# A change to a kernel

A Trainium2 kernel in raw Bass. Each change is traced through the code before it is run; then its result is given, and at the end why.

## The inputs

From the reference program:

~~~python
kernel_name = 'mk_cond_resid_d1_seqx_r2_b7dd5e'
_drawn_inputs = setup_inputs
def setup_inputs(seed: int=0):
    np.random.seed(seed)
    _w = jnp.asarray
    def _rec_inputs():
        import jax
        import jax.numpy as jnp
        _rk = jax.random.key(seed)
        x = -0.000125 + 0.9999 * jax.random.normal(jax.random.fold_in(_rk, 1), (32, 128, 2048), jnp.float32)
        _lenS = 128 - jax.random.randint(jax.random.fold_in(_rk, 7), (32,), 0, max(1, 128 // 4) + 1, jnp.int32)
        _lenS2 = 128 - jax.random.randint(jax.random.fold_in(_rk, 8), (32,), 0, max(1, 128 // 4) + 1, jnp.int32)
        itok_B_6_15 = jax.random.randint(jax.random.fold_in(_rk, 11), (32,), 6, 16, jnp.int32)
        return (x, itok_B_6_15)
    x, itok_B_6_15 = _rec_inputs()
    def _L0_cond_setup():
        import jax, jax.numpy as jnp
        import numpy as np
        B, S, D_IN, D_OUT = (4, 1024, 2048, 2048)
        RANK, MAX_LORAS = (16, 32)
        key = jax.random.key(seed)
        ks = jax.random.split(key, 6)
        x = jax.random.normal(ks[0], (B, S, D_IN), dtype=jnp.float32)
        adapter_ids = jax.random.randint(ks[1], (B,), 0, MAX_LORAS)
        base_weight = jax.random.normal(ks[2], (D_OUT, D_IN), dtype=jnp.float32) * D_IN ** (-0.5)
        base_bias = jax.random.normal(ks[3], (D_OUT,), dtype=jnp.float32) * 0.01
        lora_A_w = jax.random.normal(ks[4], (MAX_LORAS, RANK, D_IN), dtype=jnp.float32) * D_IN ** (-0.5)
        lora_B_w = jax.random.normal(ks[5], (MAX_LORAS, D_OUT, RANK), dtype=jnp.float32) * RANK ** (-0.5)
        return {'x': x, 'adapter_ids': adapter_ids, 'base_weight': base_weight, 'base_bias': base_bias, 'lora_A_w': lora_A_w, 'lora_B_w': lora_B_w}
    _L0_cond_all = _L0_cond_setup()
    _L0_cond_in = {k: v for k, v in _L0_cond_all.items() if k in ('base_weight', 'base_bias', 'lora_A_w', 'lora_B_w')}
    del _L0_cond_all
    return {'x': x, 'itok_B_6_15': itok_B_6_15, 'L0_cond_base_weight': _L0_cond_in['base_weight'], 'L0_cond_base_bias': _L0_cond_in['base_bias'], 'L0_cond_lora_A_w': _L0_cond_in['lora_A_w'], 'L0_cond_lora_B_w': _L0_cond_in['lora_B_w']}
def setup_inputs(seed=0):
    import zlib
    import numpy as np
    out = dict(_drawn_inputs(seed))
    spreads = {}
    factors = {'L0_cond_base_bias': 8.0}
    for name, (base, spread) in spreads.items():
        noise = np.random.default_rng([zlib.crc32(name.encode()), seed]).standard_normal(out[name].shape)
        drawn = base * np.exp(spread * noise) if base else spread * noise
        out[name] = jnp.asarray(drawn.astype(out[name].dtype))
    for name, factor in factors.items():
        out[name] = (out[name] * factor).astype(out[name].dtype)
    return out
~~~

## The kernel

This version passes the check below. Parts that the changes do not touch are left out, as marked.

~~~python
from collections import namedtuple
from contextlib import ExitStack
import numpy as np
import concourse.bass as bass
from concourse import mybir
from concourse.alu_op_type import AluOpType as ALU
P = 128
SEQS = 32
ROWS = 128
D_IN = 2048
D_OUT = 2048
RANK = 16
ADAPTERS = 32
CHUNKS = D_IN // P
KC = CHUNKS // 2
HALF = D_OUT // 2
BANK = 512
TILES = SEQS // 2
PAIRS = TILES // 2
PEELED = PAIRS - 2
SLOTS = 12
AHEAD = SLOTS - KC
AC = 2 * RANK
HI_AT = (RANK, AC + HALF)
LO_AT = (0, AC + HALF + RANK)
WIDE = AC + HALF + AC
BANKS_A = 3
COLS_A = (HALF + AC) // BANKS_A
H_BANK = (0, BANKS_A - 1)
H_AT = (0, COLS_A - AC)
DMA = 16
P1, P2, P6, P5, P4, P7, P3 = PHASES = range(7)
H_PHASES = (P1, P2, P5, P4)
LORA_PHASES = (P2, P4, P7, P3)
H_ENDS = (P2, P4)
SUM_PHASES = (P6, P7)
S1, S2 = 0, 1
MAIN = {P1: (0, 0), P2: (0, 1), P6: (1, 0), P5: S1, P4: (1, 1), P7: (0, 0)}
MORE = {P6: ((1, 1), (0, 0)), P7: ((1, 0),)}
MORE_AT = {P6: ((2, 4), (3, 4)), P7: ((3,), (5,))}
# ... lines 41 to 47 stand in the diff
INNER = (("a11", X11, (0, 0)), ("s2", Y, 0), ("a12", X11, (1, 0)), ("s1", Z, 1), ("s3", V, 3), ("a22", W21, 2),
         ("s4", U, (1, 1)))
M = len(INNER)
HC = KC // 2
UNITS = 2 * M
UNIT_LOAD = {2: 0, 3: 1, 4: 2, 5: 3, 6: 4, 7: 5, 8: 6, 10: 7, 12: 8, 14: 9}
UNIT_SPLIT = {t + 1: u for t, u in UNIT_LOAD.items()}
INNER_PREP = {8: 8, 11: 9}
INNER_PREP_AT = (6, 3, 5)
DIAGONAL = ((0, 0), (1, 1))
FIRST_CHUNKS = [(j, k) for k in range(5) for j in range(2)] + [(j, k) for j in range(2) for k in range(5, KC)]
PIECES = (None,) + tuple((half, q) for half in range(2) for q in range(4))
PIECE_IN = {P1: range(5), P4: range(5, 9)}
PIECE_AT = (3, 5)
PIECE_LOAD = {(P1, 1): 0, (P1, 3): 1, (P1, 6): 2, (P1, 9): 3, (P1, 12): 4,
              (P4, 0): 5, (P4, 2): 6, (P4, 4): 7, (P4, 6): 8}
PIECE_SPLIT = {(ph, t + 1): n for (ph, t), n in PIECE_LOAD.items()}
COLS_B = 3 * RANK + 2
TURN_AFTER, LORA_AFTER = 1, 2
Tile = namedtuple("Tile", "ph i j")
def after(tile, d):
    at = tile.j + d
    i, j = tile.i + at // 2, at % 2
    if isinstance(i, int) and not 0 <= i < PAIRS:
        return Tile(tile.ph + i // PAIRS, i % PAIRS, j)
    return Tile(tile.ph, i, j)
def row(tile):
    return 2 * tile.i + tile.j
def place(tile):
    return TILES * tile.ph + row(tile)
def nth(tile, phases):
    return TILES * phases.index(tile.ph) + row(tile)
def is_first(tile):
    return isinstance(tile.i, int) and tile.i == 0 and tile.j == 0
def is_last(tile):
    return isinstance(tile.i, int) and tile.i == PAIRS - 1 and tile.j == 1
def sums_by(tile):
    before = TILES * sum(len(MORE[ph]) for ph in SUM_PHASES if ph < tile.ph)
    return before + len(MORE.get(tile.ph, ())) * (row(tile) if tile.ph in SUM_PHASES else 0)
def loads_before(ph):
    n = [0] * BUFFERS
    for q in range(ph):
        n[0] += PAIRS
        n[1] += PAIRS
        if q == P1:
            for b, times in zip(PREP_AT, (2, 1, 1)):
# ... lines 94 to 104 left out
def stores_before(ph):
    n = [0] * BUFFERS
    for q in range(ph):
        if q == P1:
            for b, times in zip(PREP_AT, (2, 1, 1)):
                n[b] += times * KC
        if q == P4:
            for b, times in zip(INNER_PREP_AT, (2, 1, 1)):
                n[b] += times * len(INNER_PREP)
        if q == P6:
            for b in (0, 1, 2, 3):
                n[b] += PAIRS
        if q in (P2, P5, P7):
            for j in range(2):
                for b in OUT_AT[q][j]:
                    n[b] += PAIRS
    return n
LOADS = [loads_before(ph) for ph in PHASES]
STORES = [stores_before(ph) for ph in PHASES]
def pieces(ph, j):
    if ph not in H_PHASES:
        return [(o, 0, BANK, o * BANK) for o in range(2)]
    found, out = [], 0
    for o in range(BANKS_A):
        low = AC if (j == 0 and o == 0) else 0
        n = COLS_A - AC if o == H_BANK[j] else COLS_A
        found.append((o, low, n, out))
        out += n
    return found
def slot(ph, k):
    return (KC * ph + k) % SLOTS
def slot_runs(ph):
    first = slot(ph, 0)
    n = min(KC, SLOTS - first)
    return [(first, 0, n)] + ([(0, n, KC - n)] if n < KC else [])
def prep_at(tile):
    if tile.ph == P4:
# ... lines 142 to 149 stand in the diff
    m = n - KC
    loads = [LOADS[P4][b] for b in INNER_PREP_AT]
    stores = [STORES[P4][b] for b in INNER_PREP_AT]
    return (INNER_PREP_AT, (loads[0] + len(PIECE_IN[P4]) + 2 * m, loads[1] + m, loads[2] + m),
            (stores[0] + 2 * m, stores[1] + m, stores[2] + m))
def unit_diags(u):
    before = sum(INNER[v // 2][2] in DIAGONAL for v in range(u + 1))
    return KC + 2 * KC + 4 * len(INNER_PREP) + 2 * before
def lora_kernel(nc, xT, wT, bias, aT, bT, ids, w_sums, q_sums, s_sums, u4, bias_rows, b_stacks, out):
    f32, f32r = mybir.dt.float32, mybir.dt.float32r
    COPY = mybir.ActivationFunctionType.Copy
    ctx = ExitStack()
    with ctx:
        slab_at = (nc.sbuf_base + 31) // 32 * 32
        SLAB = (nc.sbuf_usable_end - slab_at) // 32 * 32
        ctx.enter_context(nc.sbuf_tensor("slab", [P, SLAB], mybir.dt.uint8))
        spot = [slab_at]
        def at(name, shape, dt, offset=None):
            o = spot[0] if offset is None else offset
            if offset is None:
                spot[0] += 4 * int(np.prod(shape[1:]))
                assert spot[0] <= slab_at + SLAB, spot[0] - slab_at - SLAB
            return nc.alloc_sbuf_tensor_at(name, shape, dt, offset=o)
        w_hi = at("w_hi", [P, SLOTS, WIDE], f32r)
        w_raw_at = spot[0]
        w_lo = at("w_lo", [P, SLOTS, HALF], f32r)
        w_raw = at("w_raw", [P, SLOTS, HALF], f32, offset=w_raw_at)
        x_hi = at("x_hi", [P, 2, KC, ROWS], f32r)
        x_lo = at("x_lo", [P, 2, KC, ROWS], f32r)
# ... lines 179 to 183 left out
        a_raw = at("a_raw", [P, 2, CHUNKS, RANK], f32)
        h_part = at("h_part", [P, TILES * AC], f32)
        h_keep = at("h_keep", [P, SEQS * RANK], f32)
        h_sum = at("h_sum", [P, AC], f32)
# ... lines 188 to 192 left out
        acc = [ctx.enter_context(nc.psum_tensor(f"acc{j}", [P, BANKS_A, BANK], f32)) for j in range(2)]
        turned = ctx.enter_context(nc.psum_tensor("turned", [P, BANK], f32))
        def sem(name):
            return ctx.enter_context(nc.semaphore(name))
# ... lines 197 to 199 left out
        pool_out = [sem(f"pool_out{b}") for b in range(BUFFERS)]
# ... lines 201 to 212 left out
        w_lo_done = sem("w_lo_done")
# ... lines 214 to 252 left out
        def unit_hi(u):
            if 4 <= u < 10:
                return keep_r[:, 2 * (u - 4) * HALF:(2 * (u - 4) + 1) * HALF]
            return w_hi[:, unit_slot(u), AC:AC + HALF]
# ... lines 257 to 260 left out
        def unit_lo(u):
            return keep_r[:, (2 * (u - 4) + 1) * HALF:(2 * (u - 4) + 2) * HALF] if 4 <= u < 10 else w_lo[:, unit_slot(u)]
# ... lines 263 to 274 left out
        def temp(n):
            return keep[:, 12 * HALF + n * BANK:12 * HALF + (n + 1) * BANK]
        IN1, IN2, IN3, IN4, M1, U2, U4, M7 = (temp(n) for n in range(8))
        def operand(p, name):
            half = slice(0, BANK) if name[-1] == "1" else slice(BANK, HALF)
# ... lines 280 to 282 left out
        def part_of(xs, g):
            q = g % 4
            return xs[:, q // 2, HC * (q % 2):HC * (q % 2) + HC]
# ... lines 286 to 289 left out
        def bank(where):
            return acc[where[0]][:, where[1]]
        def x_count(tile):
            return place(tile) - 1
        def used_up(ph, k):
            return (TILES * ph + TILES - 1) * (KC - AHEAD) + k + 1
        def seq_of(tile, rows):
            return rows * TILES + row(tile)
        def h_at(tile):
            return (seq_of(tile, 1 if tile.ph in (P4, P7) else 0)) * RANK
        def whole_of(tile):
            if tile.ph in LORA_PHASES:
                return lora_done, nth(tile, LORA_PHASES) + 1
            return summed, place(tile) + 1
        def piece_to(n, part):
            return piece_of(n, b_stack[:, part] if n < 5 else pool[:, PIECE_AT[part]].bitcast(f32r))
# ... lines 306 to 308 left out
        def _(sp):
            def adapter_of(seq):
                return sp.value_load(ids_sb[0:1, bass.ds(seq, 1)], min_val=0, max_val=ADAPTERS - 1)
            def block_of(tile, which):
                if which in (S1, S2):
                    return s_sums[which, bass.ds(row(tile), 1)].rearrange("o p (k r) -> o p k r", k=KC)
                rows, half = which
                return xT[bass.ds(seq_of(tile, rows), 1), :, half * KC:(half + 1) * KC]
            def load_x(tile):
                ph, i, j = tile
                if place(tile) < 4:
# ... lines 320 to 322 left out
                if ph in (P6, P5) and STORES[ph][j] + (i if ph == P6 else 0):
                    sp.wait_ge(pool_out[j], DMA * (STORES[ph][j] + (i if ph == P6 else 0)))
                if ph == P5:
                    b = MORE_AT[P6][j][0]
                    sp.wait_ge(pool_out[b], DMA * (STORES[P6][b] + i + 1))
# ... lines 328 to 330 left out
                for n, (which, b) in enumerate(zip(MORE[ph], MORE_AT[ph][j])):
                    stored = STORES[ph][b] + (i if ph == P6 and n == 0 else 0)
                    if stored:
                        sp.wait_ge(pool_out[b], DMA * stored)
# ... lines 335 to 337 left out
                    read = sums_by(tile) - (0 if ph == P6 else 1)
                    if read > 0 and not (ph == P6 and n == 0):
# ... lines 340 to 342 left out
            def store_sums(tile):
                _, i, j = tile
                for n, b in enumerate((MORE_AT[P6][j][0], j)):
                    sp.wait_ge(x_summed, sums_by(tile) + n + 1)
                    sp.dma_start(s_sums[n, bass.ds(row(tile), 1)], pool[:, b]).then_inc(pool_out[b], DMA)
            def load_a(tile):
                n = nth(tile, H_PHASES)
                adapter = adapter_of(seq_of(tile, 0 if tile.ph in (P1, P2) else 1))
                if not (isinstance(n, int) and n < 2):
# ... lines 352 to 354 left out
                else:
                    half = 1 if tile.ph == P2 else 0
                    sp.dma_start(a_raw[:, tile.j, 0:KC],
                                 aT[bass.ds(adapter, 1), :, half * KC:(half + 1) * KC]).then_inc(a_in[tile.j], DMA)
            def load_b(tile):
                ph, i, j = tile
                n = nth(tile, LORA_PHASES)
                adapter = adapter_of(seq_of(tile, 0 if ph in (P2, P3) else 1))
                if n == 0:
                    sp.wait_ge(bias_spread, 2 * DMA)
                if i == 0 and ph == P2:
# ... lines 366 to 370 left out
                half = 0 if ph in (P2, P4) else 1
# ... lines 372 to 382 left out
            def store_piece(n):
                sp.wait_ge(piece_split, n + 1)
                if n == 0:
                    for part in range(2):
                        sp.dma_start(bias_rows[part], piece_to(n, part).bitcast(f32)).then_inc(piece_out, DMA)
                    return
                half, q = PIECES[n]
                for first, part in ((0, 0), (RANK, 0), (2 * RANK, 1)):
                    sp.dma_start(b_stacks[8 * q:8 * q + 8, half, first:first + RANK],
                                 piece_to(n, part).bitcast(f32)).then_inc(piece_out, DMA)
            def spread_bias():
                sp.wait_ge(piece_out, 2 * DMA)
                for half in range(2):
                    rows = bias_rows[:, half * KC:(half + 1) * KC].rearrange("q p n -> q (p n)")
                    sp.dma_start(b_stacks[:, half, 3 * RANK:COLS_B],
                                 rows.rearrange("(o q) n -> o q n", o=1).to_broadcast([ADAPTERS, 2, HALF])
                                 ).then_inc(bias_spread, DMA)
            def load_out(tile):
                ph, i, j = tile
                if ph != P7:
                    return
                b = OUT_AT[ph][j][0]
                sp.wait_ge(pool_out[b], DMA * (STORES[ph][b] + i))
                sp.dma_start(pool[:, b], u4[bass.ds(row(tile), 1)]).then_inc(pool_in[b], DMA)
            def store(tile):
                ph, i, j = tile
                if ph not in (P2, P5, P7):
                    return
                t = row(tile)
                sp.wait_ge(acc_read, place(tile) + 1)
                wheres = {P2: [out[bass.ds(t, 1), :, 0:HALF]],
                          P5: [u4[bass.ds(t, 1)]],
                          P7: [out[bass.ds(TILES + t, 1), :, HALF:]]}[ph]
                for b, where in zip(OUT_AT[ph][j], wheres):
                    sp.dma_start(where, pool[:, b]).then_inc(pool_out[b], DMA)
                if ph == P7:
                    sp.dma_start(out[bass.ds(TILES + t, 1), :, 0:HALF],
                                 keep[:, bass.ds(t * HALF, HALF)]).then_inc(keep_out, DMA)
            def load_w(ph, k):
                if ph == P1:
                    what = wT[0, k]
# ... lines 424 to 434 stand in the diff
                        sp.wait_ge(summed, TILES * (ph - 1))
                load_w(ph, k)
            def load_w_rest(ph):
                for k in range(AHEAD, KC):
                    sp.wait_ge(chunk_used, used_up(ph - 1, k - AHEAD))
                    load_w(ph, k)
            def quadrant(unit, rows, columns):
                k = KC + HC * rows + 2 * unit
                return wT[1, k:k + 2, :, columns * BANK:(columns + 1) * BANK].rearrange("k p n -> p k n")
            def two_chunks(what):
                return what.rearrange("p (k n) -> p k n", k=2)
            def prep_load(n):
                at, _, out_count = prep_place(n)
                if n == KC:
                    sp.wait_ge(piece_split, len(PIECES))
                    sp.wait_ge(piece_out, DMA * (2 + 3 * 8))
                for b, count in zip(at, out_count):
                    if count:
                        sp.wait_ge(pool_out[b], DMA * count)
                if n < KC:
                    whats = (wT[0, n], wT[1, n], wT[1, KC + n])
                else:
                    whats = [quadrant(n - KC, *q) for q in ((0, 0), (0, 1), (1, 1))]
                for b, what in zip(at, whats):
                    to = pool[:, b] if n < KC else two_chunks(pool[:, b])
                    sp.dma_start(to, what).then_inc(pool_in[b], DMA)
            def prep_store(n):
                at = prep_place(n)[0]
                sp.wait_ge(w_summed, 4 * n + 3)
                for b, which in zip(at, (1, 3, 0)):
                    to = w_sums[which, n] if n < KC else q_sums[which, n - KC]
                    sp.dma_start(to, pool[:, b]).then_inc(pool_out[b], DMA)
            def prep_load_last(n):
                at, _, out_count = prep_place(n)
                a = at[0]
                sp.wait_ge(pool_out[a], DMA * (out_count[0] + 1))
                if n < KC:
                    sp.dma_start(pool[:, a], wT[0, KC + n]).then_inc(pool_in[a], DMA)
                else:
                    sp.dma_start(two_chunks(pool[:, a]), quadrant(n - KC, 1, 0)).then_inc(pool_in[a], DMA)
            def prep_store_last(n):
                a = prep_place(n)[0][0]
                sp.wait_ge(w_summed, 4 * n + 4)
                to = w_sums[2, n] if n < KC else q_sums[2, n - KC]
                sp.dma_start(to, pool[:, a]).then_inc(pool_out[a], DMA)
            def load_unit(u):
                if u == 0:
                    for b in INNER_PREP_AT:
                        sp.wait_ge(pool_out[b], DMA * STORES[P7][b])
# ... lines 484 to 490 left out
                if isinstance(what, int):
# ... lines 492 to 494 left out
            def load_a_block(p, s):
                if p == 0:
                    sp.wait_ge(x_lo_done, x_count(Tile(P7, PAIRS - 1, s)))
                elif p == 1 and s == 0:
                    sp.wait_ge(pool_out[6], DMA * STORES[P3][6])
# ... lines 500 to 511 left out
            def load_u_block(p, s):
                if p == 0 and s == 0:
                    sp.wait_ge(pool_out[2], DMA * STORES[P3][2])
# ... lines 515 to 526 left out
            def pairs():
                load_pair_b(0, 0)
                load_a_block(1, 0)
                load_u_block(0, 0)
                load_u_block(0, 1)
                load_a_block(1, 1)
                for s in range(2):
                    load_s_block(1, s)
                store(Tile(P7, PAIRS - 1, 1))
                load_pair_b(0, 1)
                for s in range(2):
                    load_u_block(1, s)
                for p in range(PAIRS):
                    if p + 1 < PAIRS:
                        load_pair_b(p + 1, 0)
                    if p + 2 < PAIRS:
                        for s in range(2):
                            load_a_block(p + 2, s)
                            load_s_block(p + 2, s)
                    store_pair(p, 1)
                    if p + 1 < PAIRS:
                        load_pair_b(p + 1, 1)
                    store_pair(p, 0)
                    if p + 2 < PAIRS:
                        for s in range(2):
                            load_u_block(p + 2, s)
            def step(tile):
                ph, i, j = tile
                one, two = after(tile, 1), after(tile, 2)
                if two.ph < P3:
# ... lines 557 to 562 stand in the diff
                load_out(tile)
                if ph == P7 and row(tile) in UNIT_LOAD:
                    load_unit(UNIT_LOAD[row(tile)])
                if ph == P7 and is_last(tile):
                    for u in range(10, UNITS):
                        load_unit(u)
# ... lines 569 to 579 stand in the diff
                    load_w_rest(one.ph)
                if one.ph == P6:
                    store_sums(one)
                if place(tile):
# ... lines 584 to 595 stand in the diff
                s = slice(2 * g, 2 * g + 2)
                sp.dma_start(x_raw(j)[:, s], xT[j, :, s]).then_inc(first_in[j][g], DMA)
            sp.dma_start(ids_sb[:], ids).then_inc(ids_in, DMA)
            first_group(0, 0)
            load_w(P1, 0)
            sp.wait_ge(ids_in, DMA)
            load_a(Tile(P1, 0, 0))
            first_group(1, 0)
            load_w(P1, 1)
            load_a(Tile(P1, 0, 1))
            for g in range(1, 4):
                first_group(0, g)
                first_group(1, g)
                load_w(P1, 2 * g)
                load_w(P1, 2 * g + 1)
            for i in range(PAIRS):
                for j in range(2):
                    step(Tile(P1, i, j))
            for ph in PHASES[P2:P3]:
                for i in range(PAIRS):
                    for j in range(2):
                        step(Tile(ph, i, j))
            pairs()
            sp.wait_ge(keep_out, DMA * TILES)
            for b in range(BUFFERS):
                if STORES[P3][b]:
                    sp.wait_ge(pool_out[b], DMA * STORES[P3][b])
            for b in range(4):
                sp.wait_ge(u_block_out[b], DMA * PAIRS // 2)
        @block.scalar
        def _(act):
            def x_high(tile):
# ... lines 628 to 632 left out
                act.wait_ge(summed, place(tile) - 1)
                nc.scalar.activation(x_hi[:, j], x_raw(j), COPY).then_inc(x_hi_done, 1)
            def w_high(ph, k):
                s = slot(ph, k)
# ... lines 637 to 640 left out
                nc.scalar.activation(w_hi[:, s, AC:AC + HALF], w_raw[:, s], COPY).then_inc(w_hi_done, 1)
            def a_high(tile):
                ph, i, j = tile
                n = nth(tile, H_PHASES)
                if ph == P4:
                    act.wait_ge(a_taken, row(tile) + 1)
                else:
                    act.wait_ge(a_in[j], DMA * (PAIRS * H_PHASES.index(ph) + i + 1))
                if not (isinstance(n, int) and n < 2):
                    act.wait_ge(summed, place(tile) - 1)
                runs = slot_runs(ph)
                for s, k, m in runs:
                    did = nc.scalar.activation(w_hi[:, s:s + m, HI_AT[j]:HI_AT[j] + RANK], a_raw[:, j, k:k + m], COPY)
                did.then_inc(a_hi_done, 1)
            def piece_high(n):
# ... lines 656 to 658 left out
                if n == PIECE_IN[P4][0]:
                    for b in PIECE_AT:
                        act.wait_ge(pool_out[b], DMA * STORES[P4][b])
                nc.scalar.activation(piece_to(n, 0), piece_of(n, pool[:, B_AT]),
                                     COPY).then_inc(piece_hi_done, 1)
            def h_high(tile):
                n = nth(tile, LORA_PHASES)
                if tile.ph in H_ENDS:
                    act.wait_ge(h_summed, TILES * H_ENDS.index(tile.ph) + row(tile) + 1)
# ... lines 668 to 671 left out
                h = h_keep[:, bass.ds(h_at(tile), RANK)].rearrange("p (c r) -> p c r", c=1)
                nc.scalar.activation(h_cols[:, 0:AC + AC].rearrange("p (c r) -> p c r", c=2)[:, :, 0:RANK],
                                     h.to_broadcast([P, 2, RANK]), COPY).then_inc(h_hi_done, 1)
            def h_out(tile):
                n = nth(tile, LORA_PHASES)
# ... lines 677 to 680 left out
            def step(tile):
                ph, i, j = tile
                back, one = after(tile, -1), after(tile, 1)
                if place(tile) and back.ph in H_ENDS:
                    h_high(back)
                if one.ph == P6 and back.ph == P2:
                    h_out(back)
                if one.ph < P3:
                    x_high(one)
                    if one.ph in H_PHASES:
                        a_high(one)
                if place(tile) and back.ph in LORA_PHASES and not (one.ph == P6 and back.ph == P2):
                    h_out(back)
                if is_first(tile) and place(tile):
# ... lines 695 to 698 left out
                if ph == P7 and row(tile) in UNIT_SPLIT:
                    unit_high(UNIT_SPLIT[row(tile)])
                if (ph, row(tile)) in PIECE_SPLIT:
                    piece_high(PIECE_SPLIT[ph, row(tile)])
                if i >= PEELED and ph + 1 < P3:
                    w_high(ph + 1, row(tile) - 2 * PEELED)
# ... lines 705 to 715 left out
            def part_high(g):
                p, o = divmod(g, M)
# ... lines 718 to 728 left out
                nc.scalar.activation(part_of(x_hi, g), operand(p, name), COPY).then_inc(part_hi_done, 1)
# ... lines 730 to 744 left out
            def pair_h_high(p, s):
# ... lines 746 to 748 left out
                at = pair_row(p, s) * RANK
                h = h_keep[:, at:at + RANK].rearrange("p (c r) -> p c r", c=1)
                nc.scalar.activation(h_cols[:, 0:AC + AC].rearrange("p (c r) -> p c r", c=2)[:, :, 0:RANK],
                                     h.to_broadcast([P, 2, RANK]), COPY).then_inc(h_hi_done, 1)
# ... lines 753 to 777 left out
            def first_high(j, g):
                act.wait_ge(first_in[j][g], DMA)
                s = slice(2 * g, 2 * g + 2)
                nc.scalar.activation(x_hi[:, j, s], x_raw(j)[:, s], COPY).then_inc(first_hi, 1)
# ... lines 782 to 792 left out
            for ph in PHASES[P1:P3]:
                for i in range(PAIRS):
                    for j in range(2):
                        if place(Tile(ph, i, j)):
# ... lines 797 to 799 left out
        def _(dve):
            def x_low(tile):
                j = tile.j
                dve.wait_ge(x_hi_done, x_count(tile))
                nc.vector.tensor_tensor(x_lo[:, j], x_raw(j), x_hi[:, j], ALU.subtract).then_inc(x_lo_done, 1)
# ... lines 805 to 807 left out
            def w_diag(k):
                dve.wait_ge(w_in[slot(P1, k)], DMA)
                add_eye(w_raw[:, slot(P1, k)], k * P)
            def prep_diag(n, b):
# ... lines 812 to 814 left out
                for c in range(2):
                    add_eye(pool[:, b], c * BANK + (2 * (n - KC) + c) * P)
            def prep_diags(n, parts):
                return KC + (2 * n + parts if n < KC else 2 * KC + 4 * (n - KC) + 2 * parts)
            def w_low(ph, k):
                s = slot(ph, k)
                dve.wait_ge(w_hi_done, KC * ph + k + 1)
                nc.vector.tensor_tensor(w_lo[:, s], w_raw[:, s], w_hi[:, s, AC:AC + HALF],
                                        ALU.subtract).then_inc(w_lo_done, 1)
            def a_low(tile):
                ph, i, j = tile
                dve.wait_ge(a_hi_done, nth(tile, H_PHASES) + 1)
                hi, lo = HI_AT[j], LO_AT[j]
                for s, k, m in slot_runs(ph):
                    did = nc.vector.tensor_tensor(w_hi[:, s:s + m, lo:lo + RANK], a_raw[:, j, k:k + m],
                                                  w_hi[:, s:s + m, hi:hi + RANK], ALU.subtract)
# ... lines 831 to 848 left out
            def sum_x(tile):
                ph, i, j = tile
                dve.wait_ge(pool_in[j], DMA * (LOADS[ph][j] + i))
                for n, b in enumerate(MORE_AT[ph][j]):
                    dve.wait_ge(pool_in[b], DMA * (LOADS[ph][b] + (row(tile) if ph == P6 and n == 1 else i) + 1))
                if ph == P6:
                    s1, more = MORE_AT[P6][j]
# ... lines 856 to 862 left out
            def h_of(j):
                return acc[j][:, H_BANK[j], H_AT[j]:H_AT[j] + AC]
            def h_total(tile):
                n = TILES * H_ENDS.index(tile.ph) + row(tile)
                dve.wait_ge(summed, place(tile) + 1)
                dve.wait_ge(acc_read, TILES * (P1 if tile.ph == P2 else P5) + row(tile) + 1)
                nc.vector.tensor_tensor(h_sum[:], h_of(tile.j), h_part[:, bass.ds(row(tile) * AC, AC)],
                                        ALU.add).then_inc(h_paired, 1)
                dve.wait_ge(h_paired, n + 1)
                nc.vector.tensor_tensor(h_keep[:, bass.ds(h_at(tile), RANK)], h_sum[:, 0:RANK], h_sum[:, RANK:AC],
                                        ALU.add).then_inc(h_summed, 1)
            def h_low(tile):
                n = nth(tile, LORA_PHASES)
                dve.wait_ge(h_hi_done, n + 1)
                nc.vector.tensor_tensor(h_cols[:, RANK:AC], h_keep[:, bass.ds(h_at(tile), RANK)], h_cols[:, 0:RANK],
                                        ALU.subtract).then_inc(h_cols_ready, 1)
            def keep_sums(tile):
                dve.wait_ge(summed, place(tile) + 1)
                rows = keep[:, bass.ds(row(tile) * HALF, HALF)]
                nc.vector.tensor_tensor(rows, acc[tile.j][:, 0:2].rearrange("p b n -> p (b n)"), rows,
                                        ALU.add).then_inc(p7_kept, 1)
            def read_out(tile):
                ph, i, j = tile
                t = row(tile)
                dve.wait_ge(*whole_of(tile))
                if ph in (P2, P5):
                    b = OUT_AT[ph][j][0]
                    if ph == P2 and i == 0 and j == 0:
                        dve.wait_ge(piece_split, len(PIECE_IN[P1]))
                    dve.wait_ge(acc_read, place(tile))
                    if STORES[ph][b] + i:
                        dve.wait_ge(pool_out[b], DMA * (STORES[ph][b] + i))
# ... lines 895 to 897 left out
                if ph in (P1, P5):
                    nc.vector.tensor_copy(h_part[:, bass.ds(t * AC, AC)], h_of(j))
                if ph in H_PHASES:
                    parts = [(acc[j][:, o, low:low + n], first, n) for o, low, n, first in pieces(ph, j)]
                else:
                    parts = [(acc[j][:, 0:2].rearrange("p b n -> p (b n)"), 0, HALF)]
                for sums, first, n in parts:
                    to = keep[:, bass.ds(t * HALF + first, n)]
                    if ph == P1:
                        did = nc.vector.tensor_copy(to, sums)
                    if ph in (P6, P4):
                        did = nc.vector.tensor_tensor(to, sums, to, ALU.add)
                    if ph in (P2, P5, P7):
                        rows = pool[:, OUT_AT[ph][j][0], first:first + n]
                        did = nc.vector.tensor_tensor(rows, sums, rows if ph == P7 else to, ALU.add)
                did.then_inc(acc_read, 1)
            def step(tile):
                ph, i, j = tile
                back, one = after(tile, -1), after(tile, 1)
                if place(tile) and back.ph not in LORA_PHASES:
                    read_out(back)
                if place(tile) and back.ph in H_ENDS:
                    h_total(back)
                    h_low(back)
                if place(tile) and back.ph == P7:
# ... lines 923 to 927 left out
                if one.ph in H_PHASES and one.ph < P3:
                    a_low(one)
                if is_first(tile) and place(tile):
                    for k in range(KC - 2, KC):
                        w_low(ph, k)
                if place(tile) and back.ph in LORA_PHASES:
# ... lines 934 to 936 left out
                if prep_at(tile)[1] == 1:
                    prep(prep_at(tile)[0])
                if ph == P7:
                    h_low(tile)
                if ph == P7 and row(tile) in UNIT_SPLIT:
                    unit_diag(UNIT_SPLIT[row(tile)])
                    unit_low(UNIT_SPLIT[row(tile)])
                if (ph, row(tile)) in PIECE_SPLIT:
                    piece_low(PIECE_SPLIT[ph, row(tile)])
                if i >= PEELED and ph + 1 < P3:
                    w_low(ph + 1, row(tile) - 2 * PEELED)
# ... lines 948 to 950 left out
            def unit_diag(u):
# ... lines 952 to 954 left out
                for c in range(2):
                    add_eye(unit_raw(u), c * BANK + (2 * (u % 2) + c) * P)
            def unit_low(u):
                dve.wait_ge(w_hi_done, KC * P3 + u + 1)
                nc.vector.tensor_tensor(unit_lo(u), unit_raw(u), unit_hi(u), ALU.subtract).then_inc(w_lo_done, 1)
# ... lines 960 to 966 left out
            def inner_sum(p, n):
# ... lines 968 to 970 left out
                a21, a22 = a_block(p, 1)[:, 0:BANK], a_block(p, 1)[:, BANK:HALF]
# ... lines 972 to 979 left out
            def part_low(g):
                p, o = divmod(g, M)
# ... lines 982 to 984 left out
                nc.vector.tensor_tensor(part_of(x_lo, g), operand(p, INNER[o][0]).rearrange("p (k r) -> p k r", k=HC),
                                        part_of(x_hi, g), ALU.subtract).then_inc(part_lo_done, 1)
            def pair_h_low(p, s):
# ... lines 988 to 990 left out
                at = pair_row(p, s) * RANK
                nc.vector.tensor_tensor(h_cols[:, RANK:AC], h_keep[:, at:at + RANK], h_cols[:, 0:RANK],
                                        ALU.subtract).then_inc(h_cols_ready, 1)
            def onto(p, s, half, where):
                rows = u_block(p, s)[:, half * BANK:(half + 1) * BANK]
# ... lines 996 to 1072 left out
            def first_low_part(j, g):
                dve.wait_ge(first_hi, 2 * g + j + 1)
                s = slice(2 * g, 2 * g + 2)
                nc.vector.tensor_tensor(x_lo[:, j, s], x_raw(j)[:, s], x_hi[:, j, s],
# ... lines 1077 to 1093 left out
            for ph in PHASES[P1:P3]:
                for i in range(PAIRS):
                    for j in range(2):
                        if place(Tile(ph, i, j)):
# ... lines 1098 to 1100 left out
        def _(gp):
# ... lines 1102 to 1106 left out
            def add_pair(p):
                def add(s, half, what):
                    rows = u_block(p, s)[:, half * BANK:(half + 1) * BANK]
# ... lines 1110 to 1120 left out
            def clear_b(pieces):
                gp.wait_ge(piece_out, DMA * (3 * pieces - 1))
                nc.gpsimd.memset(b_stack[:].bitcast(f32), 0.0).then_inc(b_cleared, 1)
            def take_a(tile):
                j = tile.j
                gp.wait_ge(a_in[j], DMA * (PAIRS * H_PHASES.index(P4) + tile.i + 1))
                nc.gpsimd.tensor_tensor(a_raw[:, j, 0:KC], a_raw[:, j, KC:], a_raw[:, j, 0:KC],
                                        ALU.subtract).then_inc(a_taken, 1)
            def step(tile):
                ph, i, j = tile
                two = after(tile, 2)
                if two.ph == P4:
                    take_a(two)
                if prep_at(tile)[1] == 2:
                    prep_last(prep_at(tile)[0])
                if ph == P1 and i == PAIRS - 1 and j == 0:
                    clear_b(PIECE_IN[ph][-1] + 1)
            nc.gpsimd.memset(eye_raw, 0.0).then_inc(eye_filled, 1)
            gp.wait_ge(eye_filled, 1)
            nc.gpsimd.affine_select(out=eye_raw, in_=eye_raw, compare_op=ALU.not_equal, fill=1.0, base=0,
                                    pattern=[[-1, P]], channel_multiplier=1).then_inc(eye_filled, 1)
            gp.wait_ge(eye_filled, 2)
            nc.gpsimd.tensor_copy(eye[:], eye_raw).then_inc(eye_filled, 1)
            nc.gpsimd.memset(h_cols[:].bitcast(f32), 0.0).then_inc(eye_filled, 1)
            gp.wait_ge(eye_filled, 4)
            nc.gpsimd.memset(h_cols[:, 3 * RANK:COLS_B].bitcast(f32), 1.0).then_inc(eye_filled, 1)
            gp.wait_ge(eye_filled, 5)
            gp.nop().then_inc(ready, 1)
            for ph in PHASES[P1:P3]:
                for i in range(PAIRS):
                    for j in range(2):
                        step(Tile(ph, i, j))
            for p in range(PAIRS):
# ... lines 1154 to 1192 stand in the diff
                    mm.then_inc(summed, 1)
            def turn(tile):
                n = nth(tile, LORA_PHASES)
                pe.wait_ge(h_cols_ready, n + 1)
                if not (isinstance(n, int) and n == 0):
                    pe.wait_ge(h_ready, n)
                nc.tensor.matmul(turned[:, 0:ROWS], h_cols[:], eye[:],
                                 start=True, stop=True).then_inc(h_turned, 1)
            def low_rank(tile):
                ph, _, j = tile
                n = nth(tile, LORA_PHASES)
                pe.wait_ge(b_in[j], DMA * (PAIRS * LORA_PHASES.index(ph) + tile.i + 1))
                if ph == P7:
                    pe.wait_ge(p7_kept, row(tile) + 1)
                pe.wait_ge(h_ready, n + 1)
                for o, low, m, first in pieces(ph, j):
                    mm = nc.tensor.matmul(acc[j][:, o, low:low + m], h_stack[:], b_stack[:, j, first:first + m],
                                          start=False, stop=True,
                                          skip_group_check=ph == P7 or (ph in H_PHASES and o == H_BANK[j]))
                mm.then_inc(lora_done, 1)
            def begin(tile):
                ph, i, j = tile
                pe.wait_ge(x_lo_done, x_count(tile))
                pe.wait_ge(acc_read, place(tile) - 1)
                if ph in H_PHASES:
                    pe.wait_ge(a_ready, nth(tile, H_PHASES) + 1)
            def whole(tile):
                back = after(tile, -1)
                begin(tile)
                for k in range(KC):
                    chunk(tile, k)
                    if back.ph in LORA_PHASES and k == TURN_AFTER:
                        turn(back)
                    if back.ph in LORA_PHASES and k == LORA_AFTER:
                        low_rank(back)
            def product(p, o):
# ... lines 1229 to 1233 left out
                if p == 0:
                    pe.wait_ge(w_lo_done, KC * P3 + 2 * o + 2)
                for k in range(HC):
                    u, at = 2 * o + k // 2, slice(k % 2 * BANK, (k % 2 + 1) * BANK)
                    hi, lo = part_of(x_hi, g)[:, k], part_of(x_lo, g)[:, k]
                    first, end = k == 0 and not onto, k == HC - 1 and o != 5
                    nc.tensor.matmul(bank(where), hi, unit_hi(u)[:, at], start=first, stop=False,
                                     skip_group_check=again)
                    nc.tensor.matmul(bank(where), lo, unit_hi(u)[:, at], start=False, stop=False,
                                     skip_group_check=again)
                    mm = nc.tensor.matmul(bank(where), hi, unit_lo(u)[:, at], start=False, stop=end,
                                          skip_group_check=again)
                mm.then_inc(part_used, 1)
# ... lines 1247 to 1251 left out
            def pair_low_rank(p, s):
# ... lines 1253 to 1259 left out
                for half, where in enumerate(wheres):
                    mm = nc.tensor.matmul(bank(where), h_stack[:], b_stack[:, s, half * BANK:(half + 1) * BANK],
                                          start=where == U, stop=s == 1, skip_group_check=where in (X11, V))
                mm.then_inc(lora_done, 1)
# ... lines 1264 to 1287 left out
            for j, k in FIRST_CHUNKS:
# ... lines 1289 to 1292 left out
                chunk(Tile(P1, 0, j), k)
            for ph in PHASES[P1:P3]:
                if ph != P1:
                    if ph == P2:
# ... lines 1297 to 1304 left out
def kernel(x, itok_B_6_15, L0_cond_base_weight, L0_cond_base_bias, L0_cond_lora_A_w, L0_cond_lora_B_w):
# ... lines 1306 to 1313 left out
    arrays = {
# ... lines 1315 to 1317 left out
        "aT": laid(a.reshape(ADAPTERS, RANK, CHUNKS, P).transpose(0, 3, 2, 1)),
# ... lines 1319 to 1334 left out
~~~

## The check

Each version is built for the chip and then run in the instruction-level simulator with its race detector on. The run must end, and the outputs must be finite and agree with the reference within bounds. A version can fail by a data race, a semaphore race, a deadlock, NaN or inf, wrong values, a read of memory that it has not written, or a refusal by the build. The simulator fills memory that was never written with NaN and refuses most reads of bytes that still belong to an earlier tile.

## Change 1, to the kernel above

~~~diff
--- before.py
+++ after.py
@@ -41,7 +41,7 @@
 OUT_AT = {P2: ((6,), (5,)), P5: ((2,), (4,)), P7: ((2,), (4,))}
 B_AT = 6
 PREP_AT = (2, 3, 4)
-PREP_FROM = 2
+PREP_FROM = {P1: 2, P2: 1}
 BUFFERS = 7
 WARM = 24
 X11, Y, Z, V, W21, U = (0, 0), (0, 1), (0, 2), (1, 0), (1, 1), (1, 2)
@@ -142,8 +142,11 @@
         for t, n in INNER_PREP.items():
             if 0 <= row(tile) - t < 3:
                 return n, row(tile) - t
-    n, part = divmod(place(tile) - PREP_FROM, 3)
-    return (n, part) if 0 <= n < KC else (None, None)
+    if tile.ph in PREP_FROM:
+        n, part = divmod(row(tile) - PREP_FROM[tile.ph], 3)
+        if 0 <= n < KC // 2:
+            return n + KC // 2 * (tile.ph == P2), part
+    return None, None
 def prep_place(n):
     if n < KC:
         return PREP_AT, (2 * n, n, n), (2 * n, n, n)
@@ -424,11 +427,13 @@
                 elif ph == P2:
                     what = wT[0, KC + k]
                 else:
+                    if ph == P6:
+                        sp.wait_ge(pool_out[PREP_AT[2]], DMA * (k + 1))
                     what = w_sums[ph - P6, k]
                 sp.dma_start(w_raw[:, slot(ph, k)], what).then_inc(w_in[slot(ph, k)], DMA)
             def load_w_first(ph, k):
                 if k == 0:
-                    if ph == P6:
+                    if ph == P5:
                         for b in PREP_AT:
                             sp.wait_ge(pool_out[b], DMA * STORES[P2][b])
                     if ph >= 2:
@@ -557,6 +562,11 @@
                     load_x(two)
                     if two.ph in H_PHASES:
                         load_a(two)
+                chunk, part = prep_at(after(tile, -1)) if place(tile) else (None, None)
+                if part == 1:
+                    prep_store(chunk)
+                if part == 2:
+                    prep_store_last(chunk)
                 if ph == P7 and i == PAIRS - 1:
                     load_a_block(0, j)
                     load_s_block(0, j)
@@ -569,11 +579,6 @@
                 early = row(tile) - (2 * PEELED - 1)
                 if ph + 1 < P3 and 0 <= early < AHEAD:
                     load_w_first(ph + 1, early)
-                chunk, part = prep_at(tile)
-                if part == 0:
-                    prep_load(chunk)
-                if part == 2:
-                    prep_load_last(chunk)
                 if (ph, row(tile)) in PIECE_LOAD:
                     load_piece(PIECE_LOAD[ph, row(tile)])
                 if is_last(tile) and one.ph < P3:
@@ -584,12 +589,13 @@
                     store(after(tile, -1))
                 if one.ph in LORA_PHASES and one.ph < P3:
                     load_b(one)
-                if part == 1:
-                    prep_store(chunk)
-                if part == 2:
-                    prep_store_last(chunk)
                 if (ph, row(tile)) in PIECE_SPLIT:
                     store_piece(PIECE_SPLIT[ph, row(tile)])
+                chunk, part = prep_at(tile)
+                if part == 0:
+                    prep_load(chunk)
+                if part == 2:
+                    prep_load_last(chunk)
                 if tile == Tile(P1, 3, 0):
                     spread_bias()
             def first_group(j, g):
@@ -1154,39 +1160,47 @@
                 add_pair(p)
         @block.tensor
         def _(pe):
-            def with_hi(ph, j, k, part):
+            def bank_hi(ph, j, k, part, o):
                 xs = (x_hi, x_lo)[part][:, j, k]
                 s = slot(ph, k)
-                if ph in H_PHASES:
-                    base = (0, AC)[j]
-                    for o in range(BANKS_A):
-                        ends = part == 1 and o == H_BANK[j]
-                        low, high = (0, COLS_A)
-                        if ends:
-                            low, high = (RANK, COLS_A) if j == 0 else (0, COLS_A - RANK)
-                        mm = nc.tensor.matmul(acc[j][:, o, low:high], xs,
-                                              w_hi[:, s, base + o * COLS_A + low:base + o * COLS_A + high],
-                                              start=(k == 0 and part == 0), stop=(k == KC - 1 and ends))
-                else:
-                    for o in range(2):
-                        mm = nc.tensor.matmul(acc[j][:, o], xs, w_hi[:, s, AC + o * BANK:AC + (o + 1) * BANK],
-                                              start=(k == 0 and part == 0), stop=False)
+                if ph not in H_PHASES:
+                    return nc.tensor.matmul(acc[j][:, o], xs, w_hi[:, s, AC + o * BANK:AC + (o + 1) * BANK],
+                                            start=(k == 0 and part == 0), stop=False)
+                base = (0, AC)[j]
+                ends = part == 1 and o == H_BANK[j]
+                low, high = (0, COLS_A)
+                if ends:
+                    low, high = (RANK, COLS_A) if j == 0 else (0, COLS_A - RANK)
+                return nc.tensor.matmul(acc[j][:, o, low:high], xs,
+                                        w_hi[:, s, base + o * COLS_A + low:base + o * COLS_A + high],
+                                        start=(k == 0 and part == 0), stop=k == KC - 1 and ends)
+            def bank_lo(ph, j, k, piece):
+                end = k == KC - 1
+                o, low, n, first = piece
+                return nc.tensor.matmul(acc[j][:, o, low:low + n], x_hi[:, j, k],
+                                        w_lo[:, slot(ph, k), first:first + n], start=False,
+                                        stop=end and (ph not in LORA_PHASES or ph == P7),
+                                        skip_group_check=end and ph in H_PHASES and o == H_BANK[j])
+            def by_banks(ph, j, k):
+                for piece in pieces(ph, j):
+                    bank_hi(ph, j, k, 0, piece[0])
+                    bank_hi(ph, j, k, 1, piece[0])
+                    if piece[0] == 0:
+                        pe.wait_ge(w_lo_done, KC * ph + k + 1)
+                    mm = bank_lo(ph, j, k, piece)
                 return mm
-            def with_lo(ph, j, k):
-                end = k == KC - 1
-                for o, low, n, first in pieces(ph, j):
-                    mm = nc.tensor.matmul(acc[j][:, o, low:low + n], x_hi[:, j, k],
-                                          w_lo[:, slot(ph, k), first:first + n], start=False,
-                                          stop=end and (ph not in LORA_PHASES or ph == P7),
-                                          skip_group_check=end and ph in H_PHASES and o == H_BANK[j])
+            def by_parts(ph, j, k):
+                for part in range(2):
+                    for piece in pieces(ph, j):
+                        bank_hi(ph, j, k, part, piece[0])
+                pe.wait_ge(w_lo_done, KC * ph + k + 1)
+                for piece in pieces(ph, j):
+                    mm = bank_lo(ph, j, k, piece)
                 return mm
             def chunk(tile, k):
                 ph, _, j = tile
                 pe.wait_ge(w_hi_done, KC * ph + k + 1)
-                with_hi(ph, j, k, 0)
-                with_hi(ph, j, k, 1)
-                pe.wait_ge(w_lo_done, KC * ph + k + 1)
-                mm = with_lo(ph, j, k)
+                mm = by_parts(ph, j, k) if isinstance(tile.i, int) and tile.i == 0 else by_banks(ph, j, k)
                 if k < KC - AHEAD:
                     mm.then_inc(chunk_used, 1)
                 if k == KC - 1:
~~~

### Trace

1. The diff, hunk by hunk.
- `PREP_FROM` becomes a dict, `{P1: 2, P2: 1}`.
- `prep_at` maps rows to prep chunks 0..3 in P1 and 4..7 in P2.
- `load_w` for P6 waits on `pool_out[4]` per k. The bulk wait in `load_w_first` moves from P6 to P5.
- sp `step`: the stores move to one tile later, right after `load_x(two)`. The prep loads move to the end of the step.
- PE: `with_hi`/`with_lo` become `bank_hi`, `bank_lo`, `by_banks` and `by_parts`. They touch `acc[j]` banks 0..2, `w_hi`, `w_lo`, `x_hi`, `x_lo`, and the wait on `w_lo_done`.

2. Schedule of `prep_at`. In P1, `divmod(row - 2, 3)` gives rows 2..13 for chunks 0..3. Chunk 3 has parts 0, 1, 2 at rows 11, 12, 13. In P2, `divmod(row - 1, 3)` gives rows 1..12, with chunk 4 at rows 1, 2, 3 and chunk 7 at 10, 11, 12. Row 14 of P1 gives n=4, refused by `n < KC // 2`, and row 0 of P2 gives n=-1, refused too. Each of the eight chunks occurs once with all three parts, in ascending order. The counts `4 * n + 3` and `2 * n` therefore still describe the real sequence. P6, P5 and P7 fall to `return None, None`, and P4 returns through its own branch or falls there.

3. sp order for one chunk, n=4. At P2 row 1 the end of the step runs `prep_load(4)`, waiting `pool_out[2]` ≥ 16·8. Chunk 3's last store is that eighth one, issued at P1 row 14 since `prep_at` of row 13 has part 2. At row 3 the top runs `prep_store(4)` for part 1 of row 2, then the end runs `prep_load_last(4)`, waiting 16·9. That increment comes from the store just issued, so the wait can be met. At row 4 `prep_store_last(4)` precedes `prep_load(5)`. Every reuse of buffer 2 waits for the full count of the store before it, so increments on one semaphore do not overlap.

4. Could sp block on work that needs a later sp instruction? `prep_store(n)` at tile t waits for the DVE's `prep` of step t-1. That needs `prep_load(n)` from the end of sp step t-2 and the x block for tile t, issued in step t-2 by `load_x(two)`. `prep_store_last(n)` waits for gp `prep_last`, whose load was issued one step earlier. The late position of `prep_load_last` puts it behind `store_piece`, for example P1 row 7 with piece 2. That waits for DVE `piece_low(2)` at row 7, fed by `load_piece(2)` at row 6. Row 7 has part 2, so the DVE runs no `prep` there. Rows 2, 4, 7, 10 and 13 all avoid part 1. It is also behind `store(after(tile, -1))`, which needs `acc_read` for t-1. The DVE reaches that readout without the load pending in this step; at a part 1 tile the load came one step before. The bodies of `prep` and `prep_last` are left out. No cycle appears in the printed lines.

5. P6 reads of `w_sums[0, k]`. `prep_store` zips `(2, 3, 4)` with `(1, 3, 0)`, so `w_sums[0, n]` leaves from buffer 4, which is `PREP_AT[2]`. It is the (n+1)th store on `pool_out[4]`, and nothing earlier than P6 stores from buffer 4 otherwise (OUT_AT of P2 is 6 and 5). The wait `DMA * (k + 1)` is exact for k=0 (16), k=4 (80) and k=7 (128). The first load is issued at P2 row 11 (`early` = 0). k=4..7 come at row 15 through `load_w_rest`. The store of chunk 7 was issued at row 12, so k=7 can proceed. Since store n+1 can only follow a load that waited for 16(n+1), partial increments cannot stand in for one another; the Trainium skill's DMA page says only the full 16 means the data landed.

6. Who covers `w_sums[1]`, `[2]`, `[3]` now? P5 loads start at P6 row 11, and `if ph == P5` waits 256, 128, 128 on buffers 2, 3, 4. P4 and P7 loads follow on sp. By P6 row 11 `store_sums` has added to `pool_out[2]` and `[3]`; could those increments satisfy the wait in place of a prep store? `load_x` for P6 already waited on `DMA * stored` with `stored = STORES[P6][b] + i`, so 256 and 128 were passed before the first such store. The order holds.

7. Buffer handover at the end of the longer prep. `load_x` of P6 row 0 is issued at P2 row 14, at the top, before that step's prep stores. Buffer 2's last store is at row 13 and buffers 3 and 4 at row 12, so all are issued already. In P4, chunk 9 has parts at rows 11, 12, 13. `prep_store(9)` is at row 13 and `prep_store_last(9)` at row 14 after `load_x` for P7 row 0. That load takes buffer 3, stored at row 13; the late one is buffer 6, which P7's MORE_AT (3, 5) and OUT_AT (2, 4) do not touch. `load_unit(0)`, at P7 row 2, waits for all three `INNER_PREP_AT` counts. Both handovers have an issued store behind every wait. `prep_load(8)` at P4 row 8 needs nine piece splits, and the last is at row 7.

8. Does the first step index badly? `prep_at(after(tile, -1)) if place(tile)` skips P1 row 0. P4 row 0 looks at P5 row 15 and gets None. The local names `chunk` and `part` are reassigned before each use.

9. PE ranges. COLS_A = 1056/3 = 352. For j=0 `pieces` gives (0,32,320,0), (1,0,352,320), (2,0,352,672); for j=1 (0,0,352,0), (1,0,352,352), (2,0,320,704). `bank_hi` gets `piece[0]` for each of the three banks, or two in other phases, so every bank is still covered. With part 1 and j=0 the columns are 16..351, as formerly. Each side sums to 1024 columns of `w_lo`.

10. Accumulation groups. In the old order, bank 1 at k=0 saw hi, lo-x, then `w_lo`; in `by_banks` it sees the same three. `start` appears once per bank at k=0 part 0, before any other write of that tile there. PSUM's skill page has `first_mm` clear only its own bank, so starting bank 1 after bank 0 has accumulated is harmless. In the H bank, `stop` at k=7 part 1 is still followed by the `w_lo` matmul with `skip_group_check`. Per-element sum order is unchanged, so the values are too.

11. Waits in `by_banks`. `w_lo_done` is awaited when `piece[0] == 0`, the first entry of every `pieces` list, ahead of the first `bank_lo`. DVE `w_low` waits only on `w_hi_done`, so it does not need the matmuls behind the wait. The returned `mm` is the last piece's matmul, and matmuls complete in program order, so `chunk_used` and `summed` cover all banks. `low_rank(back)` after k=2 targets the other `acc`. Opening chunks use `Tile(P1, 0, j)`, hence `by_parts`, the old order.

12. Weighing. No fault is found. The riskiest new access is the P6 read of `w_sums[0, k]` in DRAM while prep stores are still recent; it is closed by `sp.wait_ge(pool_out[PREP_AT[2]], DMA * (k + 1))`. What remains is the left-out bodies of `prep`, `prep_last` and parts of `load_x`. The forecast is a pass.

Verdict before the run: it passes the check (chance of passing: 91 in 100).

### Result

The version passed the check. It also gave the right result on a Trainium2 chip.

## Why change 1 passed

A near version deadlocked:

~~~text
DeadlockException: Deadlock detected!
simulate(): machine quiescent with 17 timeline(s) still parked — deadlock:
  core 0 I-1070: parked on SemWait { wait: SyncWait { sync_type: semaphore, id: 118, ant_name: Some("pool_out2"), wait_mode: sem_ge_imm, wait_value: Some(256), wait_reg: None }, receive_overhead_ns: 0 }
  core 0 I-3475: parked on SemWait { wait: SyncWait { sync_type: semaphore, id: 144, ant_name: Some("x_summed"), wait_mode: sem_ge_imm, wait_value: Some(2), wait_reg: None }, receive_overhead_ns: 4 }
[cut]
~~~

From that version to this one:

~~~diff
--- before.py
+++ after.py
@@ -42,5 +42,5 @@
 B_AT = 6
 PREP_AT = (2, 3, 4)
-PREP_FROM = {P1: 2, P2: 2}
+PREP_FROM = {P1: 2, P2: 1}
 BUFFERS = 7
 WARM = 24
~~~

The place that could break is the turn from P2 to P6 on the sync engine. In `step`, `load_x(two)` now runs before the moved prep stores. At P2 row 14, `two` is the first P6 tile. With `MORE_AT[P6][0]` equal to `(2, 4)` its load waits for `stored = STORES[P6][b] + (i if ph == P6 and n == 0 else 0)`, that is 16 stores on `pool_out[2]`, value 256. All 16 come from the prep, two per chunk.

`PREP_FROM = {P1: 2, P2: 1}` puts chunk 7 at rows 10, 11 and 12. `prep_store_last(7)` is then issued in step 13, one step before the wait.

In the near version `P2: 2` gives rows 11, 12 and 13. The sixteenth store stands in step 14, behind the wait that needs it. Only 15 stores, value 240, have been issued. The message shows this: I-1070 is parked on `pool_out2` with `wait_value: Some(256)`. I-3475, parked on `x_summed` ≥ 2, is likely a reader of the sums of the first P6 tile, which cannot be formed without that load.

The deciding rule comes from the code: a queue's wait must not precede the same queue's instruction that supplies its last increment. The message confirms it.

The trace in hindsight. The forecast was right. Step 7 decided it: `load_x` of P6 row 0 is issued at P2 row 14 "before that step's prep stores", while buffer 2's last store is at row 13. That is the one-row margin which the near version lacks. Step 12 ranked the read of `w_sums[0, k]` as riskiest instead, but step 7 had closed the tighter place. Step 4 rested on calls whose bodies, `prep` and `prep_last`, are left out; the result settles its doubt about a cycle for this version. Steps 5 and 6 recount correctly: 16, 80 and 128 for the P6 loads, and 256, 128, 128 for P5.

To carry over. When stores are moved behind a load on the same queue, find the first load whose wait counts the last of those stores, and check by row number that the store is issued in an earlier step, above all at a phase boundary.
